# A change to a kernel

A Trainium2 kernel in raw Bass. Each change is traced through the code before it is run; then its result is given, and at the end why.

## The inputs

From the reference program:

~~~python
kernel_name = 'mk_gnn_ffn_d2_gnn_r8_db3a78'
~~~

The reference program's inputs, by name, type and shape:

~~~text
x: float32 [1250, 512]
src: int32 [20000]
dst: int32 [20000]
edge_attr_2: float32 [20000, 2]
L0_gnn_Wl: float32 [3, 512, 512]
L0_gnn_bl: float32 [3, 512]
L0_gnn_Wr: float32 [3, 512, 512]
L0_gnn_br: float32 [3, 512]
L0_gnn_We: float32 [3, 2, 512]
L0_gnn_att: float32 [3, 512]
L0_gnn_b_out: float32 [3, 512]
L0_gnn_gamma: float32 [3, 512]
L0_gnn_beta: float32 [3, 512]
L0_ffn_router_w: float32 [8, 512]
L0_ffn_w_gate: float32 [8, 512, 1024]
L0_ffn_w_up: float32 [8, 512, 1024]
L0_ffn_w_down: float32 [8, 1024, 512]
L1_gnn_W1: float32 [512, 1024]
L1_gnn_a_src1: float32 [4, 256]
L1_gnn_a_dst1: float32 [4, 256]
L1_gnn_b1: float32 [1024]
L1_gnn_W2: float32 [1024, 1024]
L1_gnn_a_src2: float32 [4, 256]
L1_gnn_a_dst2: float32 [4, 256]
L1_gnn_b2: float32 [1024]
L1_gnn_Wfc: float32 [1024, 512]
L1_gnn_bfc: float32 [512]
L1_ffn_Wr: float32 [512, 8]
L1_ffn_br: float32 [8]
L1_ffn_W1: float32 [8, 512, 256]
L1_ffn_b1: float32 [8, 256]
L1_ffn_W2: float32 [8, 256, 512]
L1_ffn_b2: float32 [8, 512]
~~~

## The kernel

This version passes the check below. Parts that the changes do not touch are left out, as marked.

~~~python
import numpy as np
import concourse.bass as bass
from concourse import mybir
from concourse.alu_op_type import AluOpType as ALU
from contextlib import ExitStack, contextmanager
F32, BF16, F16 = mybir.dt.float32, mybir.dt.bfloat16, mybir.dt.float16
I16, I32, U32 = mybir.dt.int16, mybir.dt.int32, mybir.dt.uint32
ACT = mybir.ActivationFunctionType
AX = mybir.AxisListType
P = 128
N, E, D = 1250, 20000, 512
NT = -(-N // P)
LAST = N - (NT - 1) * P
KC = D // P
EP, EK = 125, 160
SUP = 2 * P
NSUP = (E + NT * (SUP - 1)) // SUP
TILES = 2 * NSUP
COLS = TILES + NT
UN = 8
STEPS = TILES // UN
GT = 8
HALVES = 2 * STEPS
BAT = 4
BATCHES = NSUP // BAT
SLOTS = 12
LAG = 8
LOOPS = (NSUP - SLOTS) // SLOTS
TAIL = SLOTS * (LOOPS + 1)
HS = 257
STEPS_IN_BODY = 47
XW = D + 4
H, C = 4, 256
HC = H * C
HW = H * (C + 1)
E0, F0 = 8, 1024
E1, F1 = 8, 256
HB0 = F0 // P
SUPS0 = (2 * NT * P + E0 * (SUP - 1)) // SUP
PICKS = 2 * NT
CHUNKS = [(0, 512), (512, 512), (1024, NT * P - 1024)]
BIG = 2.0 ** 100
SLOPE = 0.2
EPS = 1e-5
ADDS = NT + TILES * 3 // 4
NP = NT * P
HALF = NP // 2
PASSES = [(0, 4), (4, 3), (7, 3)]
BLOCKS = [(0, 4), (4, 4), (8, 2)]
CHUNKS1 = H * len(PASSES) * NT
assert TILES % UN == 0 and KC == 4 and NSUP % BAT == 0 and BAT * 2 == GT and SLOTS % BAT == 0
IDENT, IOTA, TRI, ONES = 0, P, 2 * P, 3 * P
SUPI, GI, XI, BSEL, QSEL = 4 * P, 4 * P + NSUP, 4 * P + NSUP + NT, 4 * P + NSUP + NT + 8, 4 * P + NSUP + NT + 11
TOK = QSEL + 4
CFW = TOK + NT
SEL0 = 4 * P
CBW = SEL0 + GT
def constants():
# ... lines 59 to 72 left out
    cb = np.zeros((P, CBW), np.float32)
# ... lines 74 to 81 left out
    return cf, cb, reset.reshape(EP, NT * EK)
def lin(i, per, c):
    return c if i is None else i * per + c
def span(i, per, c, n):
    return slice(c, c + n) if i is None else bass.ds(i * per + c, n)
class Steps:
    def __init__(self, engine, sem):
        self.engine, self.sem, self.n, self.loop_at, self.per = engine, sem, 0, None, 0
    def step(self, instruction):
        instruction.then_inc(self.sem, 1)
        self.n += 1
    def settle(self):
        at = self.n if self.loop_at is None else self.loop_at * self.per + self.n
        self.engine.wait_ge(self.sem, at)
    def all_but(self, last):
        self.engine.wait_ge(self.sem, self.n - last)
    @contextmanager
    def loop(self, i, count, per):
        first = self.n
        self.loop_at, self.per = i, per
        yield
        assert self.n == first + per, (self.n - first, per)
        self.loop_at, self.n = None, first + count * per
def build(nc, a, out):
    ctx = ExitStack()
    with ctx:
        def sb(name, shape, dtype=F32):
            return ctx.enter_context(nc.sbuf_tensor(name, shape, dtype))
        def sem(name):
            return ctx.enter_context(nc.semaphore(name))
        def dram(name, shape, dtype=F32):
            return nc.dram_tensor(name, shape, dtype).ap()
# ... lines 114 to 123 left out
        XRT = sb("XRT", [P, NT * D + 10 * 1280])
        X = XRT[:, 0:NT * D].rearrange("p (n d) -> p n d", d=D)
        RT = XRT[:, NT * D:NT * D + 10 * 1280]
        RA = sb("RA", [P, NT * (XW + D)])
        RW = sb("RW", [P, 8192])
        RO = sb("RO", [P, TILES * P], BF16)
        RB = sb("RB", [P, 4 * 512])
        cf = sb("cf", [P, CFW])
        cb = sb("cb", [P, CBW], BF16)
# ... lines 133 to 142 left out
        PS = ctx.enter_context(nc.psum_tensor("PS", [P, 8 * 512], F32))
        def bank(b, w=512):
            return PS[:, b * 512:b * 512 + w]
# ... lines 146 to 151 left out
        ring = ([XRT[:, XW * u:XW * u + XW] for u in range(19)] + [RW[:, 1536 + XW * u:1536 + XW * u + XW] for u in range(3)]
                + [RB[:, XW * u:XW * u + XW] for u in range(2)])
# ... lines 154 to 158 left out
        identb, bigid, negbig, onesb = cb[:, 0:P], cb[:, P:2 * P], cb[:, 2 * P:3 * P], cb[:, 3 * P:4 * P]
        ROf = RO[:, :].bitcast(F32)
        at = [0]
        def carve(region, n):
            v = region[:, at[0]:at[0] + n]
            at[0] += n
            return v
        GE = NT * EK
# ... lines 167 to 180 left out
        zr = RW[:, 0:1024].rearrange("p (b d) -> p b d", b=2)
        tmp880 = RW[:, 0:NT * NSUP].rearrange("p (n s) -> p n s", n=NT)
        wring = RW[:, 1024:1536].rearrange("p (t d) -> p t d", t=4)
        Rt, Wt, Wn = RW[:, 3084:3084 + COLS], RW[:, 3270:3270 + TILES], RW[:, 3446:3446 + TILES]
# ... lines 185 to 188 left out
        lpT = RW[:, 3924:3988].bitcast(BF16)
# ... lines 190 to 207 left out
        reset, later, Ms = first[:, 0, :], first[:, 1, :], first[:, 2, :]
# ... lines 209 to 331 left out
        s_pass = sem("s_pass")
        s_g = [sem(f"s_g{q}") for q in range(SLOTS)]
        s_apass = sem("s_apass")
        s_nidx = sem("s_nidx")
        s_z = sem("s_z")
        s_zd = sem("s_zd")
        s_st = sem("s_st")
        s_mx = sem("s_mx")
        s_ae = sem("s_ae")
        s_as = sem("s_as")
        s_ax = sem("s_ax")
        s_ab = sem("s_ab")
        s_md = sem("s_md")
        s_we = sem("s_we")
        s_ex = sem("s_ex")
        s_wb = sem("s_wb")
        s_pb = sem("s_pb")
        s_ac = sem("s_ac")
        s_h2 = sem("s_h2")
        s_lp = sem("s_lp")
        s_lt = sem("s_lt")
        s_ltc = sem("s_ltc")
        s_fc = sem("s_fc")
        s_fcd = sem("s_fcd")
# ... lines 356 to 388 left out
        def finish(sp):
            sp.wait_ge(s_out, 1)
            sp.dma_start(out[0:(NT - 1) * P, :].rearrange("(n p) d -> p n d", p=P), X[:, 0:NT - 1, :]).then_inc(s_out, 16)
            sp.dma_start(out[(NT - 1) * P:N, :], X[0:LAST, NT - 1, :]).then_inc(s_out, 16)
            sp.wait_ge(s_out, 33)
        @block.sync
        def _(sp):
# ... lines 396 to 399 left out
            sp.dma_start(cf[:, :], a["cf"]).then_inc(s_const, 16)
            sp.dma_start(cb[:, :], a["cb"]).then_inc(s_const, 16)
            sp.dma_start(X[:, 0:NT - 1, :], a["x"][0:(NT - 1) * P, :].rearrange("(n p) d -> p n d", p=P)).then_inc(s_x, 16)
            sp.wait_ge(s_padded, 1)
            sp.dma_start(X[0:LAST, NT - 1, :], a["x"][(NT - 1) * P:N, :]).then_inc(s_x, 16)
            sp.dma_start(slots_d.rearrange("(p t) c -> p (t c)", p=P), r_pad).then_inc(s_padst, 16)
            def store_rows(table, rows, before):
                for n in (0, NT // 2):
                    sp.wait_ge(s_rows, before + n + NT // 2)
                    sp.dma_start(table[n * P:(n + NT // 2) * P].rearrange("(n p) d -> p n d", p=P),
                                 rows[:, n:n + NT // 2, :]).then_inc(s_tab, 16)
            for k in range(3):
# ... lines 412 to 417 left out
                for to, of in ((bl, "L0_gnn_bl"), (br, "L0_gnn_br"), (att, "L0_gnn_att"), (bout, "L0_gnn_b_out")):
                    sp.dma_start(to, a[of][k].partition_broadcast(P)).then_inc(s_bias, 16)
                if k == 0:
                    for h in range(2):
# ... lines 422 to 431 left out
                for to, c in ((we0, 0), (we1, 1)):
                    sp.dma_start(to, a["L0_gnn_We"][k, c].partition_broadcast(P)).then_inc(s_w2, 16)
                sp.dma_start(werow, a["we_rows"][k]).then_inc(s_w2, 16)
                sp.wait_ge(s_pb, NSUP * (k + 1))
                for to, of in ((gamma, "L0_gnn_gamma"), (beta, "L0_gnn_beta")):
                    sp.dma_start(to, a[of][k].partition_broadcast(P)).then_inc(s_norm, 16)
            sp.dma_start(X[:, 0:NT - 1, :], a["x"][0:(NT - 1) * P, :].rearrange("(n p) d -> p n d", p=P)).then_inc(s_xb, 16)
            sp.dma_start(X[0:LAST, NT - 1, :], a["x"][(NT - 1) * P:N, :]).then_inc(s_xb, 16)
# ... lines 440 to 450 left out
            def load_gate_up(t, u):
                e = sp.value_load(eidx[0:1, bass.ds(t, 1)], min_val=0, max_val=E0 - 1)
                sp.dma_start(wg[u], a["L0_ffn_w_gate"][bass.ds(e, 1)].rearrange("e (c p) d -> p (e c) d", p=P)).then_inc(s_wgu[u], 16)
                sp.dma_start(wu[u], a["L0_ffn_w_up"][bass.ds(e, 1)].rearrange("e (c p) d -> p (e c) d", p=P)).then_inc(s_wgu[u], 16)
                return e
            def load_down(e, u):
                sp.dma_start(wd[u], a["L0_ffn_w_down"][bass.ds(e, 1)].rearrange("e (c p) d -> p (e c) d", p=P)).then_inc(s_wdn[u], 16)
            def super_tile0(t, u, more):
                if more:
                    sp.wait_ge(s_gu, t * HB0 + HB0)
                    e = load_gate_up(t + 2, u)
                    sp.wait_ge(s_y, t * 2 + 4)
                    load_down(e, u)
                sp.wait_ge(s_ya, t * 2 + 4)
                sp.dma_start(y_d[bass.ds(t * SUP, SUP), :].rearrange("(j p) d -> p j d", p=P), yst).then_inc(s_yst, 16)
# ... lines 466 to 476 left out
            def vectors(k):
                sp.dma_start(asv, a[f"L1_gnn_a_src{k + 1}"].rearrange("h c -> (h c)").partition_broadcast(P)).then_inc(s_ga, 16)
                sp.dma_start(adv, a[f"L1_gnn_a_dst{k + 1}"].rearrange("h c -> (h c)").partition_broadcast(P)).then_inc(s_ga, 16)
                sp.dma_start(gb, a[f"L1_gnn_b{k + 1}"].partition_broadcast(P)).then_inc(s_ga, 16)
# ... lines 481 to 522 left out
            def experts1(i, again):
                for u in range(2):
                    if again:
                        sp.wait_ge(s_yy, i * (2 * NT) + u * NT)
                    sp.dma_start(we1v[u], a["L1_ffn_W1"][bass.ds(i * 2 + u, 1)].rearrange("e (c p) d -> p (e c) d", p=P)).then_inc(s_we1[u], 16)
                    sp.dma_start(we2v[u], a["L1_ffn_W2"][bass.ds(i * 2 + u, 1)].rearrange("e (c p) d -> p (e c) d", p=P)).then_inc(s_we1[u], 16)
# ... lines 529 to 533 left out
        def _(pool):
# ... lines 535 to 552 left out
            def gathers(k, table):
                def indices(i, b, at):
                    src = slots[:, span(i, SLOTS * 2, b * UN, UN), 0:1].bitcast(I32)
                    pool.tensor_copy(idxr[:, UN * at:UN * at + UN], src.rearrange("p t c -> p (t c)")).then_inc(s_idx, 1)
                def supers(i, first, count):
                    for c in range(first, first + count):
                        b, at = c // BAT, c // BAT % 3
                        if c % BAT == 0:
                            pool.wait_ge(s_idx, lin(i, SLOTS // BAT, BATCHES * k + b + 1))
                        if i is not None or c >= SLOTS:
                            pool.wait_ge(s_pb, lin(i, SLOTS, NSUP * k + c - SLOTS + 1))
# ... lines 564 to 599 left out
            pool.wait_ge(s_tok, 16)
            pool.wait_ge(s_idx, 3 * BATCHES)
            def tokens_of(t, u):
                pool.wait_ge(s_xt, t + 1)
                pool.sem_inc(s_pass, 1)
                pool.tensor_copy(idxr[:, 2 * u:2 * u + 2], tokens[:, bass.ds(t * 2, 2)]).then_inc(s_idx, 1)
                pool.wait_ge(s_idx, t + 3 * BATCHES + 1)
                pool.sem_inc(s_pass, 1)
                for j in (2 * u, 2 * u + 1):
                    pool.indirect_dma_start(xg[:, j, :], None, h_d,
                                            bass.IndirectOffsetOnAxis(ap=idxr[:, j:j + 1], axis=0)).then_inc(s_xg[u], 16)
# ... lines 611 to 620 left out
        def _(act):
            def root(k):
                act.wait_ge(s_var, k + 1)
                act.activation(std[:, :], mv[:, :, 1], ACT.Sqrt).then_inc(s_std, 1)
            def keep_transposed(g0, parts):
                for g in range(g0, g0 + parts * NT):
                    n, c = (g - g0) // parts, 4 * ((g - g0) % parts)
                    act.wait_ge(s_tp, g + 1)
                    act.copy(xT[:, c:c + 4, n * P:n * P + P],
                             bank(6 + g % 2).rearrange("p (c t) -> p c t", c=4)).then_inc(s_tpc, 1)
            def keep_wide(g0, parts, banks, func):
                for g in range(g0, g0 + parts * NT):
                    n, c = (g - g0) // parts, 4 * ((g - g0) % parts)
                    act.wait_ge(s_tp, g + 1)
                    act.activation(xTg[:, c:c + 4, n * P:n * P + P],
                                   bank(banks[g % 2]).rearrange("p (c t) -> p c t", c=4), func).then_inc(s_tpc, 1)
            def flow(k):
                def step(i, c):
                    b = c // BAT
                    per, at = SLOTS // BAT, BATCHES * k + b
                    if c % BAT == 2 and c >= BAT and b <= BATCHES:
                        act.wait_ge(s_as, lin(i, per, at))
                        act.sem_inc(s_apass, 1)
                        act.activation(Af[:, span(i, SLOTS, BAT * (b - 1), BAT)], Af[:, span(i, SLOTS, BAT * (b - 1), BAT)],
                                       ACT.Exp).then_inc(s_ax, 1)
                    if c % BAT == 3 and c >= BAT and b <= BATCHES:
                        w, neg = Wt[:, span(i, 2 * SLOTS, UN * (b - 1), UN)], Wn[:, span(i, 2 * SLOTS, UN * (b - 1), UN)]
                        act.wait_ge(s_we, lin(i, per, at))
                        act.sem_inc(s_apass, 1)
                        act.activation(w, w, ACT.Relu).then_inc(s_ex, 1)
                        act.wait_ge(s_ex, lin(i, 3 * per, 3 * at - 2))
                        act.sem_inc(s_apass, 1)
                        act.activation(w, w, ACT.Exp, scale=-1.0).then_inc(s_ex, 1)
                        act.wait_ge(s_ex, lin(i, 3 * per, 3 * at - 1))
                        act.sem_inc(s_apass, 1)
                        act.activation(neg, w, ACT.Copy, scale=-1.0).then_inc(s_ex, 1)
                        act.wait_ge(s_ex, lin(i, 3 * per, 3 * at))
                    sup = c + 1 - LAG
                    if 0 <= sup < NSUP:
                        if NSUP * k + sup >= 2:
                            act.wait_ge(s_pb, lin(i, SLOTS, NSUP * k + sup - 1))
                        act.sem_inc(s_apass, 1)
                        for j in range(2):
                            t = 2 * sup + j
                            act.activation(wring[:, t % 4, :], iota, ACT.Abs, scale=-1.0,
                                           bias=slots[:, span(i, 2 * SLOTS, t, 1), 1:2].rearrange("p t c -> p (t c)")).then_inc(s_ab, 1)
                        for j in range(2):
                            t = 2 * sup + j
                            act.wait_ge(s_ab, lin(i, 2 * SLOTS, TILES * k + t + 1))
                            act.sem_inc(s_apass, 1)
                            last = act.activation(wring[:, t % 4, :], wring[:, t % 4, :], ACT.Relu,
                                                  scale=Wn[:, span(i, 2 * SLOTS, t, 1)], bias=Wt[:, span(i, 2 * SLOTS, t, 1)])
                        last.then_inc(s_wb, 1)
                    if c % BAT == 0 and c >= BAT and b <= BATCHES:
                        act.wait_ge(s_lt, lin(i, per, at))
                        act.copy(lpT[0:3 * GT, :], bank(7, P)[0:3 * GT, :]).then_inc(s_ltc, 1)
                for c in range(SLOTS):
                    step(None, c)
# ... lines 679 to 683 left out
            def keep_running(i, h, q, half):
                s = 2 * h + q
                n = act.value_load(nidx[0:1, bass.ds(i * 4 + s, 1)], min_val=0, max_val=NT - 1)
                act.wait_ge(s_cm[half], i * 4 + s + 1)
                act.copy(running[:, bass.ds(n * NP + half * HALF, HALF)],
                         PS[:, 2048 + 1024 * half:2048 + 1024 * half + HALF]).then_inc(s_cev[half], 1)
# ... lines 690 to 714 left out
            def keep_tokens(t, u):
                act.wait_ge(s_xt, t + 3)
                for j in range(2):
                    act.copy(xgT[:, u, :, j * P:j * P + P], bank(6 + j).rearrange("p (c t) -> p c t", c=KC)).then_inc(s_xc, 1)
            def gates(t):
                for b in range(HB0):
                    act.wait_ge(s_gu, t * HB0 + b + 1)
                    act.wait_ge(s_ht, t * HB0 + b + 1)
                    act.activation(sg[:, b % 2, :], bank(2 * (b % 2), SUP), ACT.Silu).then_inc(s_sg, 1)
# ... lines 724 to 731 left out
            def widen(n):
                act.wait_ge(s_c1, n + 1)
                if n >= 2:
                    act.wait_ge(s_ct, 3 * (n - 1))
                act.copy(wide[n % 2], counts[:, n, :]).then_inc(s_cf, 1)
# ... lines 737 to 772 left out
        def _(pe):
            mmul = nc.tensor.matmul
            def hin_block(n, c):
                return hin[:, n, c * P:c * P + P]
            def out_block(n, c):
                return outs[:, n, c * P:c * P + P]
            def transposed(g0, parts, q, src):
                for g in range(g0, g0 + parts * NT):
                    n, c = (g - g0) // parts, 4 * ((g - g0) % parts)
                    pe.wait_ge(s_h, NT * q + n + 1)
                    if g >= 2:
                        pe.wait_ge(s_tpc, g - 1)
                    for j in range(4):
                        last = nc.tensor.transpose(bank(6 + g % 2)[:, j * P:j * P + P],
                                                   src(n, c + j), ident)
                    last.then_inc(s_tp, 1)
            def outs_transposed(g0, k):
                for g in range(g0, g0 + 2 * NT):
                    n, c = (g - g0) // 2, 4 * ((g - g0) % 2)
                    pe.wait_ge(s_gev, H * NT * k + (H - 1) * NT + n + 1)
                    pe.wait_ge(s_tpc, g - 1)
                    for j in range(4):
                        last = nc.tensor.transpose(bank((3, 7)[g % 2])[:, j * P:j * P + P], out_block(n, c + j), ident)
                    last.then_inc(s_tp, 1)
            def flow(k):
                def onehots(i, t, n):
                    return Oht[:, span(i, 2 * SLOTS * P, t * P, n * P)]
                def preactivation(i, c):
                    n = pe.value_load(nidx[0:1, span(i, SLOTS, c, 1)], min_val=0, max_val=NT - 1)
                    for j in range(2):
                        t = 2 * c + j
                        u, b = t % (2 * SLOTS), bank(t % 3)
                        if t >= 3:
                            if t % 4 == 2:
                                pe.wait_ge(s_st, lin(i, 2 * SLOTS, COLS * k + NT + t - 3))
                            else:
                                pe.wait_ge(s_zd, lin(i, 2 * SLOTS * 3 // 4, ADDS * k + NT + (t - 3) // 4 * 3 + (t - 3) % 4 + 1))
                        for part in range(3):
                            mmul(b, onehots(i, t, 1), xr3f[:, bass.ds(n * (3 * D) + part * D, D)], start=(part == 0), stop=False)
                        last = mmul(b, eaT[:, span(i, SLOTS * 2 // 4 * P, t // 4 * P, P)], wez[:, t % 4, :], start=False, stop=t % 4 < 3)
                        if t % 4 == 3:
                            pe.wait_ge(s_g[c % SLOTS], lin(i, 32, arrived(k, c)))
                            last = mmul(b, ident, ring[u][:, 0:D], start=False, stop=True)
                        last.then_inc(s_z, 1)
                def transposed_logits(i, b):
                    pe.wait_ge(s_lp, lin(i, SLOTS // BAT, BATCHES * k + b + 1))
                    mmul(bank(7, P)[0:3 * GT, :], lp, identb, start=True, stop=True).then_inc(s_lt, 1)
                def masked_logits(i, b):
                    for m in range(2):
                        to = bank(3 + m)
                        mmul(to, bigid, onehots(i, UN * b + 4 * m, 4), start=True, stop=False)
                        mmul(to, negbig, onesb.unsqueeze(1).to_broadcast([P, 4, P]), start=False, stop=False)
                        if m == 0:
                            pe.wait_ge(s_ltc, lin(i, SLOTS // BAT, BATCHES * k + b + 1))
                        for j in range(4):
                            col = SEL0 + 4 * m + j
                            last = mmul(to[:, j * P:j * P + P], cb[0:3 * GT, col:col + 1].to_broadcast([3 * GT, P]), lpT[0:3 * GT, :],
                                        start=False, stop=(j == 3))
                        last.then_inc(s_mx, 1)
                def maxima_at_edges(i, b):
                    pe.wait_ge(s_md, lin(i, SLOTS // BAT, BATCHES * k + b + 1))
                    for j in range(UN):
                        last = mmul(bank(7)[:, 256 + 3 * j:259 + 3 * j], onehots(i, UN * b + j, 1), mp[:, 3 * (j // 2):3 * (j // 2) + 3],
                                    start=True, stop=True)
                    last.then_inc(s_ae, 1)
                def weighted_sum(i, c):
                    pe.wait_ge(s_wb, lin(i, SLOTS, NSUP * k + c + 1))
                    if NSUP * k + c:
                        pe.wait_ge(s_ac, lin(i, SLOTS, NSUP * k + c))
                    for j in range(2):
                        t = 2 * c + j
                        for half in range(2):
                            last = mmul(bank(5 + half, HS), wring[:, t % 4, :], ring[t % (2 * SLOTS)][:, HS * half:HS * half + HS],
                                        start=(j == 0), stop=(j == 1))
                    last.then_inc(s_pb, 1)
                def step(i, c):
                    if c < NSUP:
                        preactivation(i, c)
                    if c >= LAG:
                        weighted_sum(i, c - LAG)
                    b = c // BAT - 1
                    if 0 <= b < BATCHES:
                        if c % BAT == 0:
                            transposed_logits(i, b)
                        if c % BAT == 1:
                            masked_logits(i, b)
                        if c % BAT == 2:
                            maxima_at_edges(i, b)
                for c in range(SLOTS):
                    step(None, c)
                with pe.Fori(0, LOOPS) as i:
                    for c in range(SLOTS, 2 * SLOTS):
                        step(i, c)
                for c in range(TAIL, NSUP + LAG):
                    step(None, c)
            pe.wait_ge(s_const, 32)
            pe.wait_ge(s_tot, 1)
            mmul(bank(0, NT), tri[0:EP, 0:P], sm[0:EP, 0:NT], start=True, stop=True)
            mmul(bank(1, NT), ones[0:EP, :], sm[0:EP, 0:NT], start=True, stop=True).then_inc(s_pref, 1)
            pe.wait_ge(s_route, 1)
            pe.wait_ge(s_nidx, 1)
            for k in range(3):
# ... lines 875 to 931 left out
                for n in range(NT):
                    if n >= 3:
                        pe.wait_ge(s_zd, ADDS * k + n - 2)
                    for b in range(3):
                        mmul(bank(n % 3), identb, xr3[:, n, b, :], start=(b == 0), stop=False)
                    mmul(bank(n % 3), eaTs[:, (n // 4) * P:(n // 4) * P + P], wez[:, n % 4, :],
                         start=False, stop=True).then_inc(s_z, 1)
                pe.wait_ge(s_zd, ADDS * k + NT)
                flow(k)
            transposed(3 * NT, 1, 3, hin_block)
            def router(q):
                for n in range(NT):
                    pe.wait_ge(s_tpc, q + n + 1)
                    for c in range(KC):
                        last = mmul(bank(4)[:, 8 * n:8 * n + 8], xT[:, c, n * P:n * P + P], rw[:, c, :],
                                    start=(c == 0), stop=(c == KC - 1))
                last.then_inc(s_rt, 1)
# ... lines 949 to 951 left out
            mmul(bank(0, E0), tri, sm[:, 0:E0], start=True, stop=True)
            mmul(bank(1, E0), ones, sm[:, 0:E0], start=True, stop=True).then_inc(s_pref, 1)
            pe.wait_ge(s_exp, 1)
            pe.sem_inc(s_ht, 2)
# ... lines 956 to 958 left out
            def transpose_tokens(t, u, fill):
                pe.wait_ge(s_xg[u], fill * 32)
                for j in range(2):
                    for c in range(KC):
                        last = nc.tensor.transpose(bank(6 + j)[:, c * P:c * P + P], xg[:, 2 * u + j, c * P:c * P + P], ident)
                last.then_inc(s_xt, 1)
# ... lines 965 to 1043 left out
            for n in range(NT):
# ... lines 1045 to 1050 left out
                if n >= 2:
                    pe.wait_ge(s_cbd, n - 1)
                mmul(bank(4 + n % 2), cwT[:, n % 2, :], b2p, start=True, stop=True).then_inc(s_cb, 1)
            pe.wait_ge(s_cbd, NT)
            pe.sem_inc(s_hd, 2)
# ... lines 1056 to 1075 left out
        def _(dve):
            v = nc.vector
            S = Steps(dve, s_dve)
            do, settle = S.step, S.settle
            def norm_stats(src):
                for n in range(NT):
                    do(v.bn_stats(st[:, n, :], src[:, n, :]))
                settle()
                for n in range(NT):
                    do(v.bn_aggr(mv[:, n, :], st[:, n, :]))
                settle()
                v.tensor_scalar(mv[:, :, 1], mv[:, :, 1], EPS, None, ALU.add).then_inc(s_var, 1)
            def root_back(k):
                dve.wait_ge(s_std, k + 1)
                do(v.reciprocal(rstd[:, :], std[:, :]))
                settle()
            def layer_norm(k):
                norm_stats(X)
                root_back(k)
                for n in range(NT):
                    v.tensor_scalar(hin[:, n, :], X[:, n, :], mv[:, n, 0:1], rstd[:, n:n + 1],
                                    ALU.subtract, ALU.mult).then_inc(s_h, 1)
            def split(dst3, src, rest, done=None):
                do(v.tensor_scalar(dst3[0], src, 1.0, None, ALU.mult))
                settle()
                do(v.tensor_tensor(rest, src, dst3[0], ALU.subtract))
                settle()
                do(v.tensor_copy(dst3[1], rest))
                settle()
                last = v.tensor_tensor(dst3[2], rest, dst3[1], ALU.subtract)
                if done is not None:
                    last.then_inc(done, 1)
                else:
                    do(last)
                    settle()
# ... lines 1111 to 1186 left out
            def own_rows(k):
                for n in range(NT):
                    dve.wait_ge(s_z, COLS * k + n + 1)
                    if n >= 2:
                        dve.wait_ge(s_st, COLS * k + n - 1)
                    v.tensor_tensor(zr[:, n % 2, :], bank(n % 3), xlx[:, n, 0:D], ALU.add).then_inc(s_zd, 1)
                    dve.wait_ge(s_zd, ADDS * k + n + 1)
                    v.scalar_tensor_tensor(zr[:, n % 2, :], zr[:, n % 2, :], 0.0, att, ALU.max, ALU.mult,
                                           accum_out=Rt[:, TILES + n:TILES + n + 1]).then_inc(s_st, 1)
                dve.wait_ge(s_st, COLS * k + NT)
            def own_logits():
                own = Rt[:, TILES:COLS]
# ... lines 1199 to 1206 left out
                settle()
                do(v.tensor_reduce(Lf, tmp880.rearrange("p n s -> p s n"), AX.X, ALU.max))
                settle()
                do(v.tensor_tensor(Lf, Lf, later, ALU.add))
                do(v.memset(Mrun[:, 0:1], -BIG))
                settle()
            def flow(k):
                def logits(i, c):
                    done = COLS * k + NT + 2 * c
                    landed = arrived(k, c)
                    added = ADDS * k + NT + c // 2 * 3 + c % 2 * 2
                    apt = 2 * SLOTS * 3 // 4
                    def add(j):
                        u = (2 * c + j) % (2 * SLOTS)
                        dve.wait_ge(s_z, lin(i, 2 * SLOTS, done + j + 1))
                        v.tensor_tensor(zr[:, j ^ (c // 2 % 2), :], bank((2 * c + j) % 3), ring[u][:, 0:D], ALU.add).then_inc(s_zd, 1)
                    def logit(j, z):
                        v.scalar_tensor_tensor(zr[:, j ^ (c // 2 % 2), :], z, 0.0, att, ALU.max, ALU.mult,
                                               accum_out=Rt[:, span(i, 2 * SLOTS, 2 * c + j, 1)]).then_inc(s_st, 1)
                    dve.wait_ge(s_g[c % SLOTS], lin(i, 32, landed))
                    dve.wait_ge(s_st, lin(i, 2 * SLOTS, done - 1))
                    add(0)
                    dve.wait_ge(s_st, lin(i, 2 * SLOTS, done))
                    if c % 2 == 0:
                        add(1)
                        for j in range(2):
                            dve.wait_ge(s_zd, lin(i, apt, added + j + 1))
                            logit(j, zr[:, j ^ (c // 2 % 2), :])
                    else:
                        dve.wait_ge(s_z, lin(i, 2 * SLOTS, done + 2))
                        logit(1, bank((2 * c + 1) % 3))
                        dve.wait_ge(s_zd, lin(i, apt, added + 1))
                        logit(0, zr[:, c // 2 % 2, :])
                def finished_logits(i, b):
                    at = span(i, 2 * SLOTS, UN * b, UN)
                    dve.wait_ge(s_st, lin(i, 2 * SLOTS, COLS * k + NT + UN * (b + 1)))
                    u0 = UN * b % (2 * SLOTS)
                    for lo, hi in ((0, 3), (3, 6), (6, 8)) if u0 == 16 else ((0, 8),):
                        if u0 < 16:
                            al = XRT[:, XW * u0:XW * (u0 + UN)].rearrange("p (t d) -> p t d", d=XW)[:, :, D]
                        else:
                            region, r0 = ((XRT, XW * 16), (RW, 1536), (RB, 0))[lo // 3]
                            al = region[:, r0:r0 + XW * (hi - lo)].rearrange("p (t d) -> p t d", d=XW)[:, :, D]
                        r = Rt[:, span(i, 2 * SLOTS, UN * b + lo, hi - lo)]
                        do(v.scalar_tensor_tensor(r, r, 1.0 - SLOPE, al, ALU.mult, ALU.add))
                    settle()
                    do(v.tensor_tensor(Rt[:, at], Rt[:, at], Eat[:, at], ALU.add))
                    settle()
                    split([lp[:, GT * p:GT * p + GT] for p in range(3)], Rt[:, at], lrest, s_lp)
                def running_maxima(i, b):
                    at, at1 = span(i, SLOTS, BAT * b, BAT), span(i, SLOTS, BAT * b + 1, BAT)
                    for m in range(2):
                        dve.wait_ge(s_mx, lin(i, 2 * SLOTS // BAT, 2 * (BATCHES * k + b) + m + 1))
                        do(v.tensor_reduce(Ms[:, span(i, SLOTS, BAT * b + 2 * m, 2)], bank(3 + m).rearrange("p (s t) -> p s t", s=2), AX.X, ALU.max))
                    settle()
                    do(v.tensor_tensor(Ms[:, at], Ms[:, at], Lf[:, at], ALU.max))
                    settle()
                    do(v.tensor_tensor_scan(Mrun[:, at1], reset[:, at], Ms[:, at], Mrun[:, span(i, SLOTS, BAT * b, 1)], ALU.add, ALU.max))
                    settle()
                    mps = mp.rearrange("p (s b) -> p s b", b=3)
                    split([mps[:, :, p] for p in range(3)], Mrun[:, at1], mrest, s_md)
                    do(v.tensor_tensor(pv, Mrun[:, at], reset[:, at], ALU.add))
                    settle()
                    do(v.tensor_tensor(pv, pv, Lf[:, at], ALU.max))
                    settle()
                    v.tensor_tensor(Af[:, at], pv, Mrun[:, at1], ALU.subtract).then_inc(s_as, 1)
                def exponents(i, b):
                    at = span(i, 2 * SLOTS, UN * b, UN)
                    dve.wait_ge(s_ae, lin(i, SLOTS // BAT, BATCHES * k + b + 1))
                    do(v.tensor_reduce(Wt[:, at], PS[:, 7 * 512 + 256:7 * 512 + 256 + 3 * UN].rearrange("p (t b) -> p t b", b=3), AX.X, ALU.add))
                    settle()
                    v.tensor_tensor(Wt[:, at], Wt[:, at], Rt[:, at], ALU.subtract).then_inc(s_we, 1)
                def merge(i, c):
                    n = dve.value_load(nidx[0:1, span(i, SLOTS, c, 1)], min_val=0, max_val=NT - 1)
                    sums = RA[:, bass.ds(n * XW, D + 2)].rearrange("p (h c) -> p h c", h=2)
                    if c % BAT == 0:
                        dve.wait_ge(s_ax, lin(i, SLOTS // BAT, BATCHES * k + c // BAT + 1))
                    dve.wait_ge(s_pb, lin(i, SLOTS, NSUP * k + c + 1))
                    if NSUP * k + c:
                        dve.wait_ge(s_ac, lin(i, SLOTS, NSUP * k + c))
                    v.scalar_tensor_tensor(sums, sums, Af[:, span(i, SLOTS, c, 1)],
                                           PS[:, 5 * 512:7 * 512].rearrange("p (h c) -> p h c", h=2)[:, :, 0:HS],
                                           ALU.mult, ALU.add).then_inc(s_ac, 1)
                def step(i, c):
                    b = c // BAT - 1
                    if 0 <= b < BATCHES:
                        if c % BAT == 0:
                            finished_logits(i, b)
                        if c % BAT == 2:
                            running_maxima(i, b)
                        if c % BAT == 3:
                            exponents(i, b)
                    if c < NSUP:
                        logits(i, c)
                    if c >= LAG:
                        merge(i, c - LAG)
                for c in range(SLOTS):
                    step(None, c)
                with dve.Fori(0, LOOPS) as i, S.loop(i, LOOPS, STEPS_IN_BODY):
                    for c in range(SLOTS, 2 * SLOTS):
                        step(i, c)
                for c in range(TAIL, NSUP + LAG):
                    step(None, c)
            for k in range(3):
# ... lines 1311 to 1334 left out
                    def keep_running(i, s):
                        n = dve.value_load(nidx[0:1, bass.ds(i * 4 + s, 1)], min_val=0, max_val=NT - 1)
                        dve.wait_ge(s_cm[1], i * 4 + s + 1)
                        v.tensor_copy(running[:, bass.ds(n * NP + HALF, HALF)], PS[:, 3072:3072 + HALF]).then_inc(s_cev[1], 1)
# ... lines 1339 to 1414 left out
                for n in range(NT + 2):
# ... lines 1416 to 1422 left out
                    if n >= 2:
                        m = n - 2
                        S.all_but(2 * inside)
                        if k < 2:
                            v.tensor_scalar(hin[:, m, :], hin[:, m, :], 0.0, None, ALU.max).then_inc(s_h, 1)
                        else:
                            v.scalar_tensor_tensor(X[:, m, :], hin[:, m, :], 0.0, X[:, m, :], ALU.max, ALU.add).then_inc(s_x, 1)
                if k == 2:
                    dve.wait_ge(s_x, 32 + NT)
            layer_norm(4)
            def two_best():
                for n in range(NT):
                    do(v.max(v8[:, n, :], lg[:, n, :]))
                settle()
                for n in range(NT):
                    do(v.max_index(i8[:, n, :], v8[:, n, :], lg[:, n, :]))
                settle()
                do(v.tensor_copy(i8f, i8))
                settle()
            def place(first, second):
                eight = cf[:, XI:XI + 8].unsqueeze(1).to_broadcast([P, NT, 8])
                for to, c, val in ((dwv, 0, first), (dw2, 1, second)):
                    do(v.tensor_tensor(to, eight, i8f[:, :, c:c + 1].to_broadcast([P, NT, 8]), ALU.is_equal))
                    settle()
                    do(v.tensor_tensor(to, to, val.to_broadcast([P, NT, 8]), ALU.mult))
                    settle()
                v.tensor_tensor(dwv, dwv, dw2, ALU.add).then_inc(s_dw, 1)
# ... lines 1450 to 1508 left out
            def hidden_and_out(t):
                for b in range(HB0):
                    dve.wait_ge(s_sg, t * HB0 + b + 1)
                    if b == 0:
                        dve.wait_ge(s_y, t * 2 + 2)
                    v.tensor_tensor(hidden[:, b, :], sg[:, b % 2, :], bank(2 * (b % 2) + 1, SUP), ALU.mult).then_inc(s_ht, 1)
                dve.wait_ge(s_yst, t * 16 + 16)
                for j in range(2):
                    dve.wait_ge(s_y, t * 2 + j + 3)
                    v.tensor_copy(yst[:, j, :], bank(4 + j)).then_inc(s_ya, 1)
# ... lines 1519 to 1537 left out
            for k in range(2):
# ... lines 1539 to 1575 left out
                def larger(c):
                    w = PASSES[c // 10 % 3][1] * P
                    dve.wait_ge(s_ee, base + c + 1)
                    v.scalar_tensor_tensor(arg[c % 3][:, 0:w], arg[c % 3][:, 0:w], 1.0, wts[c % 3][:, 0:w], ALU.min, ALU.max).then_inc(s_sb, 1)
                def weigh1(c):
                    h, q, s = c // 30, c // 10 % 3, c % 10
                    t0, w = PASSES[q][0] * P, PASSES[q][1] * P
                    dve.wait_ge(s_sb, base + c + 1)
                    v.scalar_tensor_tensor(wts[c % 3][:, 0:w], arg[c % 3][:, 0:w], 1.0, countT[:, s, t0:t0 + w], ALU.min, ALU.mult).then_inc(s_wt, 1)
                def invert(g):
                    dve.wait_ge(s_ag, base + NT * (g + 1))
                    nt = PASSES[g % 3][1]
                    do(v.reciprocal(sm[:, 4 * (g % 2):4 * (g % 2) + nt].unsqueeze(2),
                                    PS[:, 2048 * (g % 2):2048 * (g % 2) + 512 * nt].rearrange("p (j c) -> p j c", c=512)[:, :, C:C + 1]))
                def settle_out(g, j):
                    n, hd = PASSES[g % 3][0] + j, g // 3
                    v.scalar_tensor_tensor(outs[:, n, C * hd:C * hd + C], bank(4 * (g % 2) + j, C), sm[:, 4 * (g % 2) + j:4 * (g % 2) + j + 1],
                                           gb[:, C * hd:C * hd + C], ALU.mult, ALU.add).then_inc(s_gev, 1)
# ... lines 1594 to 1624 left out
            settle()
            v.tensor_tensor(lg, lg, sm[:, 0:NT].unsqueeze(2).to_broadcast([P, NT, 8]), ALU.subtract).then_inc(s_re, 1)
            dve.wait_ge(s_rx, 2)
            do(v.tensor_reduce(sm[:, 10:20], lg, AX.X, ALU.add))
# ... lines 1629 to 1642 left out
            with dve.Fori(0, E1 // 2) as i:
                for u in range(2):
                    for b in range(6):
                        t0, w = CHUNKS[b // 2]
                        dve.wait_ge(s_hu, i * 12 + 6 * u + b + 1)
                        v.tensor_scalar(hT[:, b % 2, t0:t0 + w], bank(b % 2, w), b1c[:, bass.ds(i * 4 + 2 * u + b % 2, 1)], 0.0,
                                        ALU.add, ALU.max).then_inc(s_hd, 1)
                    for n in range(NT):
                        dve.wait_ge(s_yy, i * (2 * NT) + NT * u + n + 1 + NT)
# ... lines 1652 to 1655 left out
def arrived(k, c):
    uses = -(-(NSUP - c % SLOTS) // SLOTS)
    return 32 * (uses * k + c // SLOTS + 1)
def attr_parts(v, do, settle, to, slots, rest):
    for c in range(2):
        src = slots[:, :, 2 + c]
        for a in range(3):
            cols = [to[:, :, c * 9 + a * 3 + b] for b in range(3)]
            for col in cols:
                do(v.tensor_copy(col, src))
            settle()
            if a < 2:
                do(v.tensor_tensor(rest, src, cols[0], ALU.subtract))
                settle()
                src = rest
_SHAPED = ("x", "src", "dst", "edge_attr_2", "L0_gnn_Wl", "L0_gnn_bl", "L0_gnn_Wr", "L0_gnn_br", "L0_gnn_We", "L0_gnn_att",
# ... lines 1672 to 1674 left out
def kernel(**inputs):
# ... lines 1676 to 1679 left out
    cf, cb, reset = constants()
# ... lines 1681 to 1698 left out
    a = {k: nc.dram_tensor(f"in_{k}", v.shape, mybir.dt.from_np(v.dtype), kind="ExternalInput").ap() for k, v in arrays.items()}
    out = nc.dram_tensor("out", (N, D), F32, kind="ExternalOutput").ap()
# ... lines 1701 to 1704 left out
~~~

## The check

Each version is built for the chip and then run in the instruction-level simulator with its race detector on. The run must end, and the outputs must be finite and agree with the reference within bounds. A version can fail by a data race, a semaphore race, a deadlock, NaN or inf, wrong values, a read of memory that it has not written, or a refusal by the build. The simulator fills memory that was never written with NaN and refuses most reads of bytes that still belong to an earlier tile.

## Change 1, to the kernel above

~~~diff
--- before.py
+++ after.py
@@ -24,11 +24,11 @@
 BAT = 4
 BATCHES = NSUP // BAT
 SLOTS = 12
-LAG = 8
+LAG = 9
 LOOPS = (NSUP - SLOTS) // SLOTS
 TAIL = SLOTS * (LOOPS + 1)
 HS = 257
-STEPS_IN_BODY = 47
+STEPS_IN_BODY = 44
 XW = D + 4
 H, C = 4, 256
 HC = H * C
@@ -338,6 +338,7 @@
         s_st = sem("s_st")
         s_mx = sem("s_mx")
         s_ae = sem("s_ae")
+        s_mr = sem("s_mr")
         s_as = sem("s_as")
         s_ax = sem("s_ax")
         s_ab = sem("s_ab")
@@ -638,23 +639,23 @@
                 def step(i, c):
                     b = c // BAT
                     per, at = SLOTS // BAT, BATCHES * k + b
-                    if c % BAT == 2 and c >= BAT and b <= BATCHES:
+                    if c % BAT == 3 and c >= BAT and b <= BATCHES:
                         act.wait_ge(s_as, lin(i, per, at))
                         act.sem_inc(s_apass, 1)
                         act.activation(Af[:, span(i, SLOTS, BAT * (b - 1), BAT)], Af[:, span(i, SLOTS, BAT * (b - 1), BAT)],
                                        ACT.Exp).then_inc(s_ax, 1)
-                    if c % BAT == 3 and c >= BAT and b <= BATCHES:
-                        w, neg = Wt[:, span(i, 2 * SLOTS, UN * (b - 1), UN)], Wn[:, span(i, 2 * SLOTS, UN * (b - 1), UN)]
-                        act.wait_ge(s_we, lin(i, per, at))
+                    if c % BAT == 0 and c >= 2 * BAT and b - 1 <= BATCHES:
+                        w, neg = Wt[:, span(i, 2 * SLOTS, UN * (b - 2), UN)], Wn[:, span(i, 2 * SLOTS, UN * (b - 2), UN)]
+                        act.wait_ge(s_we, lin(i, per, at - 1))
                         act.sem_inc(s_apass, 1)
                         act.activation(w, w, ACT.Relu).then_inc(s_ex, 1)
-                        act.wait_ge(s_ex, lin(i, 3 * per, 3 * at - 2))
+                        act.wait_ge(s_ex, lin(i, 3 * per, 3 * at - 5))
                         act.sem_inc(s_apass, 1)
                         act.activation(w, w, ACT.Exp, scale=-1.0).then_inc(s_ex, 1)
-                        act.wait_ge(s_ex, lin(i, 3 * per, 3 * at - 1))
+                        act.wait_ge(s_ex, lin(i, 3 * per, 3 * at - 4))
                         act.sem_inc(s_apass, 1)
                         act.activation(neg, w, ACT.Copy, scale=-1.0).then_inc(s_ex, 1)
-                        act.wait_ge(s_ex, lin(i, 3 * per, 3 * at))
+                        act.wait_ge(s_ex, lin(i, 3 * per, 3 * at - 3))
                     sup = c + 1 - LAG
                     if 0 <= sup < NSUP:
                         if NSUP * k + sup >= 2:
@@ -801,12 +802,12 @@
                     n = pe.value_load(nidx[0:1, span(i, SLOTS, c, 1)], min_val=0, max_val=NT - 1)
                     for j in range(2):
                         t = 2 * c + j
-                        u, b = t % (2 * SLOTS), bank(t % 3)
-                        if t >= 3:
-                            if t % 4 == 2:
-                                pe.wait_ge(s_st, lin(i, 2 * SLOTS, COLS * k + NT + t - 3))
+                        u, b = t % (2 * SLOTS), bank(t % 4)
+                        if t >= 4:
+                            if t % 4 == 3:
+                                pe.wait_ge(s_st, lin(i, 2 * SLOTS, COLS * k + NT + t - 4))
                             else:
-                                pe.wait_ge(s_zd, lin(i, 2 * SLOTS * 3 // 4, ADDS * k + NT + (t - 3) // 4 * 3 + (t - 3) % 4 + 1))
+                                pe.wait_ge(s_zd, lin(i, 2 * SLOTS * 3 // 4, ADDS * k + NT + t // 4 * 3 + t % 4 - 2))
                         for part in range(3):
                             mmul(b, onehots(i, t, 1), xr3f[:, bass.ds(n * (3 * D) + part * D, D)], start=(part == 0), stop=False)
                         last = mmul(b, eaT[:, span(i, SLOTS * 2 // 4 * P, t // 4 * P, P)], wez[:, t % 4, :], start=False, stop=t % 4 < 3)
@@ -817,18 +818,19 @@
                 def transposed_logits(i, b):
                     pe.wait_ge(s_lp, lin(i, SLOTS // BAT, BATCHES * k + b + 1))
                     mmul(bank(7, P)[0:3 * GT, :], lp, identb, start=True, stop=True).then_inc(s_lt, 1)
-                def masked_logits(i, b):
-                    for m in range(2):
-                        to = bank(3 + m)
-                        mmul(to, bigid, onehots(i, UN * b + 4 * m, 4), start=True, stop=False)
-                        mmul(to, negbig, onesb.unsqueeze(1).to_broadcast([P, 4, P]), start=False, stop=False)
-                        if m == 0:
-                            pe.wait_ge(s_ltc, lin(i, SLOTS // BAT, BATCHES * k + b + 1))
-                        for j in range(4):
-                            col = SEL0 + 4 * m + j
-                            last = mmul(to[:, j * P:j * P + P], cb[0:3 * GT, col:col + 1].to_broadcast([3 * GT, P]), lpT[0:3 * GT, :],
-                                        start=False, stop=(j == 3))
-                        last.then_inc(s_mx, 1)
+                def masked_logits(i, b, m):
+                    to = bank(4)
+                    if m:
+                        pe.wait_ge(s_mr, lin(i, SLOTS // BAT, BATCHES * k + b + 1))
+                    mmul(to, bigid, onehots(i, UN * b + 4 * m, 4), start=True, stop=False)
+                    mmul(to, negbig, onesb.unsqueeze(1).to_broadcast([P, 4, P]), start=False, stop=False)
+                    if m == 0:
+                        pe.wait_ge(s_ltc, lin(i, SLOTS // BAT, BATCHES * k + b + 1))
+                    for j in range(4):
+                        col = SEL0 + 4 * m + j
+                        last = mmul(to[:, j * P:j * P + P], cb[0:3 * GT, col:col + 1].to_broadcast([3 * GT, P]), lpT[0:3 * GT, :],
+                                    start=False, stop=(j == 3))
+                    last.then_inc(s_mx, 1)
                 def maxima_at_edges(i, b):
                     pe.wait_ge(s_md, lin(i, SLOTS // BAT, BATCHES * k + b + 1))
                     for j in range(UN):
@@ -855,8 +857,10 @@
                         if c % BAT == 0:
                             transposed_logits(i, b)
                         if c % BAT == 1:
-                            masked_logits(i, b)
+                            masked_logits(i, b, 0)
                         if c % BAT == 2:
+                            masked_logits(i, b, 1)
+                        if c % BAT == 3:
                             maxima_at_edges(i, b)
                 for c in range(SLOTS):
                     step(None, c)
@@ -1253,12 +1257,14 @@
                     do(v.tensor_tensor(Rt[:, at], Rt[:, at], Eat[:, at], ALU.add))
                     settle()
                     split([lp[:, GT * p:GT * p + GT] for p in range(3)], Rt[:, at], lrest, s_lp)
+                def maxima(i, b, m):
+                    dve.wait_ge(s_mx, lin(i, 2 * SLOTS // BAT, 2 * (BATCHES * k + b) + m + 1))
+                    return v.tensor_reduce(Ms[:, span(i, SLOTS, BAT * b + 2 * m, 2)], bank(4).rearrange("p (s t) -> p s t", s=2), AX.X, ALU.max)
                 def running_maxima(i, b):
                     at, at1 = span(i, SLOTS, BAT * b, BAT), span(i, SLOTS, BAT * b + 1, BAT)
-                    for m in range(2):
-                        dve.wait_ge(s_mx, lin(i, 2 * SLOTS // BAT, 2 * (BATCHES * k + b) + m + 1))
-                        do(v.tensor_reduce(Ms[:, span(i, SLOTS, BAT * b + 2 * m, 2)], bank(3 + m).rearrange("p (s t) -> p s t", s=2), AX.X, ALU.max))
-                    settle()
+                    do(maxima(i, b, 1))
+                    settle()
+                    dve.wait_ge(s_mr, lin(i, SLOTS // BAT, BATCHES * k + b + 1))
                     do(v.tensor_tensor(Ms[:, at], Ms[:, at], Lf[:, at], ALU.max))
                     settle()
                     do(v.tensor_tensor_scan(Mrun[:, at1], reset[:, at], Ms[:, at], Mrun[:, span(i, SLOTS, BAT * b, 1)], ALU.add, ALU.max))
@@ -1293,9 +1299,11 @@
                         if c % BAT == 0:
                             finished_logits(i, b)
                         if c % BAT == 2:
+                            maxima(i, b, 0).then_inc(s_mr, 1)
+                        if c % BAT == 3:
                             running_maxima(i, b)
-                        if c % BAT == 3:
-                            exponents(i, b)
+                    if c % BAT == 0 and 1 <= b <= BATCHES:
+                        exponents(i, b - 1)
                     if c < NSUP:
                         logits(i, c)
                     if c >= LAG:
~~~

### Trace

1. The diff, hunk by hunk.
- Constants: `LAG` 8→9, `STEPS_IN_BODY` 47→44.
- New semaphore `s_mr`.
- ACT `step`: the Exp of `Af` moves to c%4==3. The Relu/Exp/Copy on `Wt`/`Wn` moves to c%4==0, one batch later, with new counts on `s_we` and `s_ex`.
- PE `preactivation`: the bank becomes `bank(t % 4)`, with waits on `s_st`/`s_zd` for tile t-4.
- PE `masked_logits`: one half per call, both in bank 4, the second gated by `s_mr`.
- PE `step`: halves at c%4==1 and 2, `maxima_at_edges` at 3.
- DVE: `maxima` is split out of `running_maxima`, which moves to c%4==3. `exponents(b-1)` moves to c%4==0, after `finished_logits`.

2. Sizes. NT=10 and NSUP=22550//256=88. TILES=176, COLS=186, BATCHES=22, LOOPS=6, TAIL=84, ADDS=142. The tail of the PE and DVE flows runs c=84..96.

3. Does 44 match the body? The three batches have u0 = 0, 8 and 16 in some order. `finished_logits` makes 1+1+3=5 first ops, 3 adds and 9 from `split`, so 17. `running_maxima` now has 1 reduce, 1 max, 1 scan, 3 in `split` and 2 on `pv`, so 8 each and 24 in all. `exponents` gives 3, at c=12, 16 and 20. The total is 44. The reduce of half 0 increments `s_mr` and is not a `do`. The assertion holds.

4. ACT counts. At c=8, k=0: b=2, at=2. `s_we` is awaited at 1, the increment of `exponents(0)` in DVE step 8. `s_ex` waits are 3·2-5=1, then 2, then 3, which is right for batch 0. At c=92: b=23, and b-1=22 is allowed, so batch 21 is handled. On DVE at c=92, b=22 gives `exponents(21)`. sup=c-8 at c=8 is 0, the first super of that batch, so `Wt` and `Wn` are ready before use.

5. Could the new handshake deadlock? For batch 0, PE step 5 posts `s_mx`=1, and DVE step 6 waits for 1, reduces and posts `s_mr`=1. PE step 6 waits for `s_mr`≥1, writes half 1 and posts `s_mx`=2. DVE step 7 waits for 2, later posting `s_md`. PE step 7 posts `s_ae`, and DVE step 8 takes it. Each wait looks back to work already reachable, so no cycle appears. Bank 4 for batch 1 half 0 is written at PE step 9 after `s_ltc`, which follows `s_lp` of DVE step 8. That comes after the step-7 reduce and its `settle`, so the bank is free.

6. The wait values of `preactivation`. For t=4: `s_zd` ≥ 142k+10+3+0-2 = +1, the add of tile 0. For t=5: +2, the add of tile 1. For t=6: +3, tile 2. For t=7: `s_st` ≥ 186k+10+3. In the odd step c=1, `logit(1)` comes before `logit(0)`, so the third logit is tile 3. The counts protect tile t-4, which suits four banks if the reader also uses four.

7. Does the reader use four? The DVE `logits` function is not in any hunk. `add` still reads `bank((2 * c + j) % 3)`, and the direct path still has `logit(1, bank((2*c+1) % 3))`. By hand:
- t=0,1,2: PE banks 0,1,2; DVE banks 0,1,2.
- t=3: PE bank 3; DVE bank 0.
- t=4: PE bank 0; DVE bank 1.
- t=5: PE bank 1; DVE bank 2.
- t=6: PE bank 2; DVE bank 0.
From t=3 on, most tiles are read from the wrong bank.

8. Are those wrong reads at least ordered? DVE step 1 waits `s_z` for tile 3 (done+2) and then reads bank 0 in `logit(1, ...)`. PE, at t=4, writes bank 0 with `mmul(b, onehots(i, t, 1), ...)`. Its only new wait is `s_zd` ≥ +1, met when DVE added tile 0 in step 0. Nothing between tile 3's `s_z` increment and tile 4's matmuls waits for DVE's tile-3 logit: `weighted_sum` and the batch steps do not run at c=1. PE may write bank 0 while DVE reads it, the same bank and all quadrants. The Trainium skill's PSUM page says a TensorE write and a VectorE read on one bank and quadrant must be semaphore-guarded, otherwise they collide. This is an unordered pair in the first two supers.

9. The same pattern recurs at t=4: DVE `add(0)` of step 2 reads bank 1, while PE t=5 writes bank 1 after only tile 1's add (+2). In the loop the period is 12 tiles, and only t%12 in 0..2 agree.

10. Bank 7 at the moved `exponents`. In DVE step 8, `finished_logits(1)` posts `s_lp`=2, then `exponents(0)` reads `PS[:, 7 * 512 + 256:...]`. PE step 8 `transposed_logits(1)` waits only for `s_lp` ≥ 2 and writes `bank(7, P)[0:3 * GT, :]`, partitions 0..23. The columns differ, but bank and quadrant 0 are shared, and no wait orders write and read. That is a second bank conflict, later than the first. ACT's copy of bank 7 comes after its `s_we` wait, so it does follow the read.

11. The ring under LAG 9. Super c's gather waits for `s_pb` of super c-12, which PE performs in step c-3, so there is no hang. `wring` for sup=c-8 waits for weighted sum c-10, from PE step c-1, which closes it. Parts of the projections and of `flow` on ACT and Pool are left out; the verdict does not need them.

12. Weighing. No hang, build refusal or step-count failure follows from the printed lines. The stale `% 3` in DVE `logits` gives wrong values too, but the unordered PE write and DVE read of bank 0 at tiles 3 and 4 comes in the first steps of the first layer, before any output could be compared. The bank 7 conflict is the same kind. The forecast is a data race on PSUM.

Verdict before the run: it fails with a data race (chance of passing: 2 in 100).

### Result

The version failed with a data race.

~~~text
PsumBankConflict: PSUM bank conflict (core 0): DVE READ(PS) and the earlier PE WRITE(PS) both use PSUM bank 0, partitions 0-31, and nothing orders them: the earlier instruction is PE instruction #1290 and engine DVE is only synchronized with PE instructions through #1286.
Prior Instruction I-7025 :  PE Matmult out=[dt.float32@PS_set:[[4096, 128], [1, 512]]] in=[dt.bfloat16@RW_set+13824:[[16384, 128], [1, 512]], dt.bfloat16@RW_set+8320:[[16384, 128], [1, 128]]] start_tensor_calc=False stop_tensor_calc=True tile_size=(128, 128) tile_position=(0, 0)  update:S[s_z]++1
Current Instruction I-16365 : DVE TensorScalarPtr wait:S[s_z]>=14 out=[dt.float32@RW_set+512:[[8192, 128], [1, 512]], dt.float32@RW_set+3087:[[8192, 128], [1, 1]]] in=[dt.float32@PS_set:[[4096, 128], [1, 512]], 0, dt.float32@RB_set+1536:[[2048, 128], [1, 512]]] op0=AluOpType.max reverse0=False op1=AluOpType.mult reverse1=False apply_transpose=False is_tensor_scalar_addr=False is_scalar_tensor_tensor=True is_tensor_tensor_scan=False negate_second_output=False  update:S[s_st]++1
~~~

## Trying a fix

Steps 7 and 8 hold: DVE's `s_z` ≥ 14 is layer 0's tile 3, read from bank 0; PE #1287 to #1290 are tile 4 in that bank. Both `% 3` must follow `t % 4`. Step 10's bank 7 conflict needs `exponents` before `s_lp`.

~~~diff
--- before.py
+++ after.py
@@ -1224,5 +1224,5 @@
                         u = (2 * c + j) % (2 * SLOTS)
                         dve.wait_ge(s_z, lin(i, 2 * SLOTS, done + j + 1))
-                        v.tensor_tensor(zr[:, j ^ (c // 2 % 2), :], bank((2 * c + j) % 3), ring[u][:, 0:D], ALU.add).then_inc(s_zd, 1)
+                        v.tensor_tensor(zr[:, j ^ (c // 2 % 2), :], bank((2 * c + j) % 4), ring[u][:, 0:D], ALU.add).then_inc(s_zd, 1)
                     def logit(j, z):
                         v.scalar_tensor_tensor(zr[:, j ^ (c // 2 % 2), :], z, 0.0, att, ALU.max, ALU.mult,
@@ -1239,5 +1239,5 @@
                     else:
                         dve.wait_ge(s_z, lin(i, 2 * SLOTS, done + 2))
-                        logit(1, bank((2 * c + 1) % 3))
+                        logit(1, bank((2 * c + 1) % 4))
                         dve.wait_ge(s_zd, lin(i, apt, added + 1))
                         logit(0, zr[:, c // 2 % 2, :])
@@ -1296,4 +1296,6 @@
                 def step(i, c):
                     b = c // BAT - 1
+                    if c % BAT == 0 and 1 <= b <= BATCHES:
+                        exponents(i, b - 1)
                     if 0 <= b < BATCHES:
                         if c % BAT == 0:
@@ -1303,6 +1305,4 @@
                         if c % BAT == 3:
                             running_maxima(i, b)
-                    if c % BAT == 0 and 1 <= b <= BATCHES:
-                        exponents(i, b - 1)
                     if c < NSUP:
                         logits(i, c)
~~~

Tile t and tile t-4 then share a bank on both engines, as the `s_zd` and `s_st` counts assume. `s_lp` now follows the settled bank 7 read. `exponents` waits for `s_ae` of PE's previous step, which needs nothing from this DVE step, and the body still counts 44. The remaining risk is left-out lines: ACT's tail range, or an earlier user of bank 3, now written from tile 3. That risk looks small. Chance of passing: 85 in 100.

The patched version passed the check.

The pass confirms the bank pairing, the count of 44 and the absence of a hang. It does not show the bank 7 move to be needed, since no run tested that hunk alone; the patched version was not run on a chip. It cures the fault. It gives up the chance for `finished_logits` and PE's `transposed_logits` to go ahead of `exponents`; a PE wait on `s_we` before `transposed_logits` could order bank 7 instead, so the word "needs" in the try was too strong. The `bank 3` risk and the risk in ACT's tail range were guesses at left-out lines.

## Why change 1 failed

The deciding rule is in the Trainium skill's PSUM page: a TensorE write and a VectorE read of one bank and quadrant need a semaphore between them. Before the change both engines used `t % 3` and PE waited for tile t-3, so its waits guarded the bank that DVE read. On a chip, the page measures `PSUM_COLLISION`, status 1004 and wrong data for such overlaps, and even without overlap the operand is another tile's. That chip outcome is not run here.

The trace in hindsight. Steps 7 and 8 decided it and named the reported pair.

Step 5 is false in "written at PE step 9 after `s_ltc`": the `bigid` and `negbig` matmuls of half 0 precede that wait. The `s_lp` wait in PE step 8 protects bank 4. Step 8 is false in "in the first two supers": tiles 3 and 4 belong to supers 1 and 2, the second and third.

Step 10's second conflict, `exponents` reading bank 7 after `s_lp` is posted, is absent from the patched version, which calls `exponents` before `finished_logits`. The failing run stopped earlier, so that conflict alone was not tested.

To carry over. When a PSUM rotation is changed from three banks to four, check every reader's bank index, including direct reads on another engine, against the writer's. When a reader is moved past a semaphore post, check whether that post releases a write to the same bank.
